# A change to a kernel

A Trainium2 kernel in raw Bass. Each change is traced through the code before it is run; then its result is given, and at the end why.

## The inputs

The reference program's inputs, by name, type and shape:

~~~text
x: float32 [1, 2048, 256]
ctx_1024: float32 [1, 1601, 256]
_lenS2: int32 [1]
L0_xattn_ln_g: float32 [256]
L0_xattn_ln_b: float32 [256]
L0_xattn_Wq: float32 [256, 1024]
L0_xattn_bq: float32 [1024]
L0_xattn_Wk: float32 [256, 1024]
L0_xattn_bk: float32 [1024]
L0_xattn_Wv: float32 [256, 1024]
L0_xattn_bv: float32 [1024]
L0_xattn_Wo: float32 [1024, 256]
L0_xattn_bo: float32 [256]
L0_ffn_gate_w: float32 [8, 256]
L0_ffn_w1: float32 [8, 512, 256]
L0_ffn_w2: float32 [8, 256, 512]
L0_ffn_w3: float32 [8, 512, 256]
~~~

## The kernel

This version passes the check below. Parts that the changes do not touch are left out, as marked.

~~~python
from contextlib import ExitStack
import concourse.bass as bass
from concourse import mybir
P = 128
F32 = mybir.dt.float32
BF16 = mybir.dt.bfloat16
I32 = mybir.dt.int32
U32 = mybir.dt.uint32
ALU = mybir.AluOpType
ACT = mybir.ActivationFunctionType
AX_X = mybir.AxisListType.X
S, D, H, HD = 2048, 256, 16, 64
L = 1601
E, FF = 8, 512
EPS = 1e-5
DT = D // P
KT = -(-L // P)
LP = KT * P
ST = S // P
PAIRS = H // 2
QC = 512
CH = S // QC
QT = QC // P
VW = 2 * HD + 1
BLOCKS = 2 * CH
LAG = 2
PRING = 4
QK_UNITS = 8
FT = FF // P
# ... lines 30 to 35 stand in the diff
    def __init__(self, kt):
        self.kt = kt
        self.gsize = [2] * (kt // 2) + [1] * (kt % 2)
        self.groups = len(self.gsize)
        self.pool_groups = (1, self.groups // 2 + 1)
# ... lines 41 to 52 left out
        self.block_parts = QT * len(self.parts)
        order = [m % self.groups for m in range(-2, self.groups - 2)]
# ... lines 55 to 61 left out
    def parts_of(self, s):
        i, m = divmod(s, self.groups)
        ahead, at = (2, m - self.groups + 2) if m >= self.groups - 2 else (1, m + 2)
        return [(i + ahead, n // len(self.parts), n % len(self.parts)) for n in self.parts_at[at]]
    def part_banks(self, qt, h):
        n = len(self.parts[h])
        first = (len(self.parts) * qt + h) % self.part_slots * n
        return range(first, first + n)
# ... lines 70 to 79 left out
    def unit_block(self, u):
        kind, c = divmod(u, 4)
        n = (QC, self.kc)[kind]
        return kind, slice(c * n, (c + 1) * n), n
def for_key_count(engine, length, program):
    count = engine.value_load(length)
    def choose(plans):
# ... lines 87 to 89 left out
        with engine.If(count <= plans[0] * P):
# ... lines 91 to 94 left out
def need(eng, sem, index, per, count, least=0):
    if isinstance(index, int):
        if per * index + count > 0:
            eng.wait_ge(sem, per * index + count)
    else:
        assert per * least + count > 0
        eng.wait_ge(sem, index * per + count)
def hi_half(ap):
# ... lines 103 to 110 stand in the diff
        def maker(stack):
            def sb(name, shape, dt=F32):
                return stack.enter_context(nc.sbuf_tensor(name, shape, dt))
            def pb(name, shape, dt=F32):
                return stack.enter_context(nc.psum_tensor(name, shape, dt))
            return sb, pb
# ... lines 117 to 123 stand in the diff
        wo_lo = sb("wo_lo", [P, H * HD // P, D], BF16)
        bob = sb("bob", [P, D])
        ident = cst[:, 0:P]
        rank8 = cst[:, P + KT:P + KT + 8]
        with ExitStack() as upto_attend:
            sb, _ = maker(upto_attend)
            XH = sb("XH", [P, DT, S], BF16)
            XL = sb("XL", [P, DT, S], BF16)
            CHI = sb("CHI", [P, DT, LP], BF16)
            CLO = sb("CLO", [P, DT, LP], BF16)
            ropeq = sb("ropeq", [P, 2, S])
            ropek = sb("ropek", [P, 2, LP])
            invalid = sb("invalid", [P, LP], BF16)
            validc = sb("validc", [P, KT])
# ... lines 138 to 141 left out
            wo32 = sb("wo32", [P, H * HD // P, D])
# ... lines 143 to 146 left out
def prepare(nc, sem, maker, have):
    x, ctx_in, length, g, b = (have[k] for k in ("x", "ctx_in", "length", "g", "b"))
    rope, keypos, consts, cst = (have[k] for k in ("rope", "keypos", "consts", "cst"))
    zeros = have["zeros"]
    wo, bo, w_pairs, b_pairs, bv_cols, wo32, bob = (have[k] for k in (
        "wo", "bo", "w_pairs", "b_pairs", "bv_cols", "wo32", "bob"))
    w32, w_hi, w_lo, bqk, w_loaded, w_hi_made, w_lo_made = (have[k] for k in (
        "w32", "w_hi", "w_lo", "bqk", "w_loaded", "w_hi_made", "w_lo_made"))
    XH, XL, CHI, CLO, ropeq, ropek, invalid, validc, ident_b, eps_col, ident = (have[k] for k in (
        "XH", "XL", "CHI", "CLO", "ropeq", "ropek", "invalid", "validc", "ident_b", "eps_col", "ident"))
    NT = KT + ST
    with ExitStack() as ctx:
        sb, pb = maker(ctx)
        Z = sb("Z", [P, NT, D])
        keyb = sb("keyb", [P, LP])
        valid = sb("valid", [P, LP])
        len_i = sb("len_i", [P, 1], I32)
# ... lines 164 to 167 left out
        rounds = [(0, KT), (KT, NT)]
# ... lines 169 to 180 left out
        bo_b = sb("bo_b", [P, D])
# ... lines 182 to 207 left out
        turns = [(CHI, CLO, d, t, min(4, KT - t), 0) for t in range(0, KT, 4) for d in range(DT)]
        turns += [(XH, XL, d, t, min(4, ST - t), KT) for t in range(0, ST, 4) for d in range(DT)]
        C_TURNS = sum(at == 0 for *_, at in turns)
        with nc.Block() as block:
            @block.sync
            def _(sp):
# ... lines 214 to 216 left out
                sp.dma_start(Z[0:L - full, KT - 1, :], ctx_in[0, full:L, :]).then_inc(ctx_loaded, 16)
                sp.dma_start(Z[:, KT:NT, :], x[0].rearrange("(t p) d -> p t d", p=P)).then_inc(x_loaded, 16)
# ... lines 219 to 225 left out
            def _(act):
                act.dma_start(cst[:], consts).then_inc(small_loaded, 16)
# ... lines 228 to 232 left out
                def root(r):
                    act.wait_ge(moments, r + 1)
                    gs = [n for n, group in enumerate(groups) if group[0] == r]
                    act.activation(std[:, gs[0]:gs[-1] + 1, :], mv[:, gs[0]:gs[-1] + 1, :, 1], ACT.Sqrt, scale=(1.0, 1.0 + EPS)[r],
                                   bias=(eps_col, eps2_col)[r][:]).then_inc(std_made, 1)
                def scale(n):
                    hi, lo, d, t, k, at = turns[n]
# ... lines 240 to 243 left out
                def high(n):
                    hi, lo, d, t, k, at = turns[n]
# ... lines 246 to 268 left out
            def _(dve):
                dve.memset(Z[:, KT - 1, :], 0.0).then_inc(tail_clear, 1)
                dve.memset(mv[:], 1.0).then_inc(len_made, 1)
                dve.memset(eps2_col[:], EPS * EPS)
                dve.memset(eps_col[:], EPS).then_inc(consts_made, 1)
# ... lines 274 to 290 left out
                def normalise(r):
                    for n, (rr, t, z) in enumerate(groups):
                        if rr == r:
                            for j in range(t, z):
                                ins = dve.tensor_scalar(Z[:, j, :], Z[:, j, :], mv[:, n, j - t, 0:1], rstd[:, n, j - t:j - t + 1],
                                                        ALU.subtract, ALU.mult)
                            ins.then_inc(x_normed, 1)
                def scale(n):
                    hi, lo, d, t, k, at = turns[n]
# ... lines 300 to 302 left out
                    dve.scalar_tensor_tensor(out=T32[:, n % NS, 0:k * P], in0=tp[n % NB][:, 0:k, :].rearrange("p k c -> p (k c)"),
                                             scalar=gb[:, 0, d:d + 1], in1=b_valid[:, d, t * P:(t + k) * P],
                                             op0=ALU.mult, op1=ALU.add).then_inc(scaled, 1)
                def low(n):
                    hi, lo, d, t, k, at = turns[n]
# ... lines 308 to 313 left out
                dve.tensor_copy(ident_b[:], ident)
                dve.tensor_copy(len_f[:], len_i[:]).then_inc(len_made, 1)
                dve.wait_ge(len_made, 2)
                dve.tensor_scalar(validc[:], cst[:, P:P + KT], len_f[:, 0:1], None, ALU.is_lt).then_inc(valid_cols, 1)
                reciprocals(0)
                dve.wait_ge(valid_cols, 1)
                by_key = rstd[:, 0:C_GROUPS, :].rearrange("p n t -> p (n t)")[:, 0:KT]
                dve.tensor_tensor(by_key, by_key, validc[:], ALU.mult).then_inc(valid_cols, 1)
                dve.wait_ge(valid_cols, 2)
                gs = slice(0, C_GROUPS)
                dve.scalar_tensor_tensor(out=shift[:], in0=mv[:, gs, :, 0], scalar=-1.0, in1=rstd[:, gs, :],
                                         op0=ALU.mult, op1=ALU.mult).then_inc(shift_made, 1)
# ... lines 326 to 339 left out
                for c in range(2):
                    dve.tensor_tensor(ropek[:, c, :], ropeq[:, c, 0:LP], valid[:], ALU.mult)
# ... lines 342 to 345 left out
                dve.tensor_tensor(bob[:], bias_bank[:, 0:D], bo_b[:], ALU.add)
            @block.gpsimd
            def _(pool):
                pool.memset(zeros[:], 0.0)
# ... lines 350 to 354 left out
            def _(pe):
                pe.wait_ge(small_loaded, 32)
                for n, (hi, lo, d, t, k, at) in enumerate(turns):
                    if at == 0:
# ... lines 359 to 363 left out
                    for j in range(k):
                        ins = pe.transpose(tp[n % NB][:, j, :], Z[:, at + t + j, d * P:(d + 1) * P], ident)
# ... lines 366 to 368 left out
                for j in range(J):
                    ins = pe.matmul(bias_bank[:, 0:D], bv[:, j:j + 1].to_broadcast([P, P]), wo32[:, j, :],
                                    start=j == 0, stop=j == J - 1)
                ins.then_inc(bias_ready, 1)
def attend(nc, sem, maker, have):
    XH, XL, CHI, CLO, ropeq, ropek, invalid, validc, ident_b = (have[k] for k in (
        "XH", "XL", "CHI", "CLO", "ropeq", "ropek", "invalid", "validc", "ident_b"))
    w_pairs, b_pairs, o_dram = (have[k] for k in ("w_pairs", "b_pairs", "o_dram"))
    w32, w_hi, w_lo, bqk, w_loaded, w_hi_made, w_lo_made = (have[k] for k in (
# ... lines 378 to 384 stand in the diff
        Q2 = [sb(f"Q2_{a}", [HD + 1, S], BF16) for a in range(2)]
        K1 = [sb(f"K1_{a}", [P, LP], BF16) for a in range(2)]
        K2 = [sb(f"K2_{a}", [HD + 1, LP], BF16) for a in range(2)]
        VV = [sb(f"VV_{a}", [P, KT, VW], BF16) for a in range(2)]
        next_hi = [sb("next_q_hi", [P, S], BF16), sb("next_k_hi", [P, LP], BF16)]
        next_lo = [sb("next_q_lo", [P, S], BF16), sb("next_k_lo", [P, LP], BF16)]
        next_v = sb("next_v", [P, 2, KT, VW], BF16)
        q32 = sb("q32", [P, 4, QC])
        q32s = sb("q32s", [P, 4, QC])
        by_cos = sb("by_cos", [P, 2, QC])
        by_sin = sb("by_sin", [P, QC])
        turned_raw = sb("turned_raw", [P, QC])
        turned = sb("turned", [P, 2, QC])
        key0 = sb("key0", [P, 1])
        prob = sb("prob", [P, PRING, 2, QC])
        prob_lo = sb("prob_lo", [P, PRING, 2, QC], BF16)
        part_max = sb("part_max", [P, 2, QT, 3])
        max_col = sb("max_col", [P, QT], BF16)
        o_raw = sb("o_raw", [P, 2, QT, HD + 1])
        rden = sb("rden", [P, 2, QT])
        o_out = sb("o_out", [P, 2, QT, HD])
        sc = [pb(f"sc{i}", [P, QC]) for i in range(2)]
# ... lines 407 to 433 left out
        def set_of(block_):
            return block_ // CH % 2, block_ % CH
        def body(program, loop_engine):
            for p in range(PAIRS):
                program(p, p == PAIRS - 1)
        with nc.Block() as block:
            @block.tensor
            def _(pe):
                def program(pl):
                    def project(pair, u, least=0):
# ... lines 444 to 451 left out
                        if u < QK_UNITS:
                            kind, cols, n = pl.unit_block(u)
                            hi, lo = ((XH, XL), (CHI, CLO))[kind]
                            steps = [(w, z, d) for d in range(DT) for w, z in ((w_hi, hi), (w_hi, lo), (w_lo, hi))]
                            for j, (w, z, d) in enumerate(steps):
                                ins = pe.matmul(pj[:, 0:n], w[:, kind, d, :], z[:, d, cols], start=j == 0, stop=j == len(steps) - 1)
# ... lines 458 to 464 left out
                    def scores(p, s):
                        i, m = divmod(s, pl.groups)
                        a, c = set_of(i)
                        q = slice(c * QC, (c + 1) * QC)
# ... lines 469 to 516 left out
                    def slot(p, s, last):
# ... lines 518 to 535 left out
                    pe.sem_inc(pv_done, PRING)
# ... lines 537 to 549 left out
            def _(act):
                def program(pl):
                    def load_weights(pair, least=0):
                        need(act, w_lo_made, pair, 1, 0, least)
                        act.dma_start(w32[:], w_pairs[bass.ds(pair, 1)].rearrange("a p k c n -> p (a k) c n")).then_inc(w_loaded, 16)
                        need(act, cos_done, pair, QK_UNITS, 0, least)
                        act.dma_start(bqk[:], b_pairs[bass.ds(pair, 1)].rearrange("a p k -> p (a k)")).then_inc(w_loaded, 16)
# ... lines 557 to 560 left out
                    def evacuate(pair, u, least=0):
                        kind, cols, n = pl.unit_block(u)
                        need(act, pj_ready, pair, pl.units, u + 1, least)
                        need(act, swapped[u % 4], pair, 64 * 2, 64 * (u // 4), least)
                        act.activation(q32[:, u % 4, 0:n], pj[:, 0:n], ACT.Identity,
                                       bias=bqk[:, kind:kind + 1]).then_inc(pj_read_act, 1)
                    def qk_hi(pair, u, least=0):
                        kind, cols, n = pl.unit_block(u)
# ... lines 569 to 572 left out
                        act.activation(next_hi[kind][:, cols], turned[:, u % 2, 0:n], ACT.Copy).then_inc(qk_hi_made, 1)
# ... lines 574 to 600 left out
                    def max_row(p, b_):
                        a, c = set_of(b_)
                        need(act, row_ready, p, BLOCKS, b_ + 1)
                        act.activation(Q2[a][HD:HD + 1, c * QC:(c + 1) * QC], mx[0:1, 0, :], ACT.Copy, scale=-1.0).then_inc(row_made, 1)
                    def slot(p, s, last):
# ... lines 606 to 623 left out
                    act.sem_inc(exp_done, 2)
                    act.sem_inc(o_copied, 2)
# ... lines 626 to 638 left out
            def _(dve):
                def program(pl):
                    def cosines(pair, u, least=0):
                        kind, cols, n = pl.unit_block(u)
                        need(dve, pj_read_act, pair, QK_UNITS, u + 1, least)
                        dve.sem_inc(cos_seen, 1)
                        need(dve, turn_done, pair, QK_UNITS, u - 1, least)
                        dve.scalar_tensor_tensor(out=by_cos[:, u % 2, 0:n], in0=pj[:, 0:n], scalar=bqk[:, kind:kind + 1],
                                                 in1=(ropeq, ropek)[kind][:, 0, cols], op0=ALU.add, op1=ALU.mult).then_inc(cos_done, 1)
                    def first_key(pair, least=0):
# ... lines 649 to 651 left out
                        dve.tensor_tensor(key0[:], by_cos[:, 0, 0:1], by_sin[:, 0:1], ALU.add).then_inc(key0_made, 1)
                    def turn(pair, u, least=0):
                        kind, cols, n = pl.unit_block(u)
                        if kind == 0:
# ... lines 656 to 658 left out
                            dve.tensor_tensor(turned[:, u % 2, 0:n], by_cos[:, u % 2, 0:n], by_sin[:, 0:n], ALU.add).then_inc(turn_done, 1)
# ... lines 660 to 663 left out
                        dve.scalar_tensor_tensor(out=turned[:, u % 2, 0:n], in0=invalid[:, cols], scalar=key0[:, 0:1],
                                                 in1=turned_raw[:, 0:n], op0=ALU.mult, op1=ALU.add).then_inc(turn_done, 1)
                    def v_lo(pair, v, least=0):
                        ts = pl.v_tiles(v)
                        need(dve, v_hi_made, pair, pl.v_units, v + 1, least)
                        for a in range(2):
                            ins = dve.tensor_tensor(next_v[:, a, ts[0]:ts[-1] + 1, 0:HD],
# ... lines 671 to 689 left out
                    def slot(p, s, last):
# ... lines 691 to 715 left out
                    dve.sem_inc(part_read, pl.part_slots)
# ... lines 717 to 738 left out
            def _(pool):
                def program(pl):
# ... lines 741 to 743 left out
                    def sines(pair, u, least=0):
                        kind, cols, n = pl.unit_block(u)
                        need(pool, swapped[u % 4], pair, 64 * 2, 64 * (u // 4 + 1), least)
                        need(pool, turn_done, pair, QK_UNITS, u, least)
                        pool.tensor_tensor(by_sin[:, 0:n], q32s[:, u % 4, 0:n], (ropeq, ropek)[kind][:, 1, cols], ALU.mult).then_inc(sin_done, 1)
                    def sums(pair, u, least=0):
                        kind, cols, n = pl.unit_block(u)
                        need(pool, sin_done, pair, QK_UNITS, u + 1, least)
                        pool.sem_inc(sum_seen, 1)
                        need(pool, cos_done, pair, QK_UNITS, u + 1, least)
                        pool.tensor_tensor(turned_raw[:, 0:n], by_cos[:, u % 2, 0:n], by_sin[:, 0:n], ALU.add).then_inc(sum_made, 1)
                    def qk_lo(pair, u, least=0):
                        kind, cols, n = pl.unit_block(u)
                        need(pool, qk_hi_made, pair, QK_UNITS, u + 1, least)
                        pool.tensor_tensor(next_lo[kind][:, cols], turned[:, u % 2, 0:n], next_hi[kind][:, cols],
# ... lines 759 to 771 left out
                    def output(p, i):
                        need(pool, rden_made, p, BLOCKS, i + 1)
                        need(pool, o_stored[i % 2], p, 16 * BLOCKS // 2, 16 * (i // 2 + 1))
                        pool.tensor_tensor(o_out[:, i % 2, :, :], o_raw[:, i % 2, :, 0:HD], rden[:, i % 2, :].unsqueeze(2).to_broadcast([P, QT, HD]),
                                           ALU.mult).then_inc(o_made, 1)
                    def slot(p, s, last):
# ... lines 778 to 782 left out
                    def pair(p, last):
                        for s in range(LAG, BLOCKS * pl.groups + LAG):
                            slot(p, s, last)
# ... lines 786 to 791 left out
                    pool.sem_inc(o_made, 2)
# ... lines 793 to 802 left out
                    for s in range(LAG):
                        slot(0, s, False)
# ... lines 805 to 807 left out
            def _(sp):
                def program(pl):
                    def swap(pair, u, least=0):
                        kind, cols, n = pl.unit_block(u)
# ... lines 812 to 827 left out
                        sp.dma_start(K1[a][HD:P, 0:n], next_lo[1][r, 0:n]).then_inc(k_loaded[a], 16)
                        sp.dma_start(K2[a][0:HD, 0:n], next_hi[1][r, 0:n]).then_inc(k_loaded[a], 16)
                    def load_v(pair, a):
                        need(sp, v_lo_made, pair, pl.v_units, pl.v_units, 0 if isinstance(pair, int) else 1)
                        sp.dma_start(VV[a][:, 0:pl.kt, :], next_v[:, a, 0:pl.kt, :]).then_inc(v_loaded[a], 16)
# ... lines 833 to 841 stand in the diff
                        rows = o_dram[c * QC:(c + 1) * QC, :].rearrange("(t p) d -> p t d", p=P)
                        sp.dma_start(rows[:, :, bass.ds(p * P + a * HD, HD)], o_out[:, i % 2, :, :]).then_inc(o_stored[i % 2], 16)
                    def pair(p, last):
                        for s in range(LAG, BLOCKS * pl.groups + LAG):
                            if s % pl.groups == 1 and s > pl.groups:
                                store(p, s // pl.groups - 1)
# ... lines 848 to 864 left out
                    for i in range(2):
                        sp.sem_inc(o_stored[i], 16)
# ... lines 867 to 873 left out
                    body(pair, sp)
                    for i in range(2):
                        sp.wait_ge(o_stored[i], 16 + 16 * PAIRS * BLOCKS // 2)
                for_key_count(sp, length, program)
# ... lines 878 to 897 stand in the diff
    J = H * HD // P
    with ExitStack() as ctx:
        sb, pb = maker(ctx)
        o_in = sb("o_in", [P, 2, J * P])
# ... lines 902 to 908 left out
        normed = sb("normed2", [P, 2, D])
# ... lines 910 to 917 left out
        x_in_loaded = [sem(f"x_in_loaded{c}") for c in range(CH)]
# ... lines 919 to 930 left out
        with nc.Block() as block:
            @block.sync
            def _(sp):
                for t in range(ST):
                    if t >= 2:
                        sp.wait_ge(ot_ready, t - 1)
                    sp.dma_start(o_in[:, t % 2, :], o_dram[t * P:(t + 1) * P, :]).then_inc(o_loaded[t % 2], 16)
            @block.scalar
            def _(act):
                def load_x(c):
                    act.dma_start(x1[:, c * QT:(c + 1) * QT, :],
                                  x[0, c * QC:(c + 1) * QC, :].rearrange("(t p) d -> p t d", p=P)).then_inc(x_in_loaded[c], 16)
                load_x(0)
                act.dma_start(gate_sb[:], gate).then_inc(gate_loaded, 16)
# ... lines 945 to 948 left out
                for step in range(STEPS):
# ... lines 950 to 956 left out
                    if 0 <= t < ST:
                        act.wait_ge(mv_made, t + 1)
                        act.activation(std[:, t % 2:t % 2 + 1], mv[:, t % 2, 1:2], ACT.Sqrt, bias=eps_col[:]).then_inc(sd_made, 1)
                    t = step - 4
                    if 0 <= t < ST:
# ... lines 962 to 965 left out
                        act.activation(yrows[:, t, 0:D], normed[:, t % 2, :], ACT.Copy).then_inc(y_hi_made, 1)
# ... lines 967 to 974 left out
                    if step % QT == 0 and step // QT + 1 < CH:
                        load_x(step // QT + 1)
            @block.gpsimd
            def _(pool):
                for step in range(STEPS):
# ... lines 980 to 982 left out
                        pool.tensor_tensor(half(we_lo, n), we32[:, n % WS, :], half(we_hi, n), ALU.subtract).then_inc(we_lo_made, 1)
                    t = step - 4
                    if 0 <= t < ST:
                        pool.wait_ge(y_hi_made, t + 1)
# ... lines 987 to 992 stand in the diff
                        if t % QT == 0:
                            dve.wait_ge(x_in_loaded[t // QT], 16)
                        dve.tensor_tensor(x1[:, t, :], x1[:, t, :], bob[:], ALU.add).then_inc(bias_added, 1)
                        dve.wait_ge(bias_added, t + 1)
                        dve.wait_ge(wp_ready, t + 1)
                        dve.tensor_tensor(x1[:, t, :], wp[t % 2][:, 0:D], x1[:, t, :], ALU.add).then_inc(x1_made, 1)
                        dve.wait_ge(x1_made, t + 1)
                        dve.bn_stats(stats[:, t % 2, :], x1[:, t, :]).then_inc(st_made, 1)
# ... lines 1001 to 1008 left out
                    if 0 <= t < ST:
# ... lines 1010 to 1015 left out
                        dve.tensor_scalar(normed[:, t % 2, :], x1[:, t, :], mv[:, t % 2, 0:1], rstd[:, t % 2:t % 2 + 1],
                                          ALU.subtract, ALU.mult).then_inc(nm_made, 1)
                    t = step - 5
                    if 0 <= t < ST:
                        dve.wait_ge(gp_ready, t + 1)
                        dve.tensor_copy(logits[:, t, :], gp[:, 0:E]).then_inc(gp_read, 1)
            @block.tensor
            def _(pe):
                for step in range(STEPS):
                    t = step
                    if t < ST:
# ... lines 1027 to 1029 left out
                        for j in range(J):
                            ins = pe.transpose(ot[t % 2][:, j // 4, j % 4, :], o_in[:, t % 2, j * P:(j + 1) * P], ident)
                        ins.then_inc(ot_ready, 1)
                    t = step - 1
                    if 0 <= t < ST:
# ... lines 1035 to 1038 left out
                        for n, (z, w, j) in enumerate(steps):
                            ins = pe.matmul(wp[t % 2][:, 0:D], z[:, t % 2, j, :], w[:, j, :], start=n == 0, stop=n == len(steps) - 1)
                        ins.then_inc(wp_ready, 1)
                    t = step - 4
                    if 0 <= t < ST:
# ... lines 1044 to 1046 left out
                        for d in range(DT):
                            ins = pe.transpose(yt[:, d, :], normed[:, t % 2, d * P:(d + 1) * P], ident)
                        ins.then_inc(yt_ready, 1)
                    t = step - 5
                    if 0 <= t < ST:
                        pe.wait_ge(yf_made, t + 1)
                        if t == 0:
                            pe.wait_ge(gate_loaded, 16)
                        else:
                            pe.wait_ge(gp_read, t)
                        for d in range(DT):
                            ins = pe.matmul(gp[:, 0:E], YF[:, t % 2, d, :], gate_sb[:, d, :], start=d == 0, stop=d == DT - 1)
# ... lines 1059 to 1065 stand in the diff
    multiples = cst[:, at + P + E * E:at + P + E * E + ST]
    tile_numbers = cst[:, at + P + E * E + ST:at + P + E * E + ST + MT]
    W3, W2 = DT * FF, 2 * DT * FF
    TURN = 6
    TURNS = (MT - 2) // TURN - 1
    COLS = -(-MT // TURN) * TURN
    with ExitStack() as ctx:
        sb, pb = maker(ctx)
# ... lines 1074 to 1080 left out
        count = sb("count", [P, E])
# ... lines 1082 to 1086 left out
        slot = sb("slot", [P, 2, ST], U32)
# ... lines 1088 to 1090 left out
        ended = sb("ended", [1, MT, E])
        owner_f = sb("owner_f", [1, 2, MT])
        owner = sb("owner", [1, MT], I32)
        scatter_f = sb("scatter_f", [1, 2, MT])
        scatters = sb("scatters", [1, MT], I32)
# ... lines 1096 to 1109 stand in the diff
        pxt = pb("pxt", [P, 2, DT, P], BF16)
        pht = [pb(f"pht{i}", [P, 2, FT, P], BF16) for i in range(2)]
        py = [pb(f"py{i}", [P, 512]) for i in range(2)]
        pc = pb("pc", [P, 512])
        routed, picked, exp_made, chosen_made, counted, slots_made, owner_made, stores_made = (sem(n) for n in (
            "routed", "picked", "exp_made", "chosen_made", "counted", "slots_made", "owner_made", "stores_made"))
        scattered_low, scattered_high = sem("scattered_low"), sem("scattered_high")
        rows_placed = sem("rows_placed")
        load_turn = sem("load_turn")
        x_tile = [sem(f"x_tile{i}") for i in range(TURN)]
        xt_ready, xt_made = sem("xt_ready"), sem("xt_made")
        up1_ready, up3_ready = sem("up1_ready"), sem("up3_ready")
        silu_made = sem("silu_made")
        hid_made = sem("hid_made")
        hid_lo_made = sem("hid_lo_made")
        ht_ready = sem("ht_ready")
        ht_hi_made, ht_lo_made = sem("ht_hi_made"), sem("ht_lo_made")
# ... lines 1127 to 1134 stand in the diff
        def body(program, engine):
            program(0, range(1, MT), True)
        with nc.Block() as block:
            @block.sync
            def _(sp):
# ... lines 1140 to 1164 stand in the diff
                                 x1[:, c * QT:(c + 1) * QT, :]).then_inc(stored, 16)
                sp.wait_ge(stored, 16 * CH)
            @block.scalar
            def _(act):
                def silu(i, q=0):
                    need(act, up1_ready, q, TURN, i + 1)
                    need(act, hid_made, q, TURN, i)
                    act.activation(act_s[:, i % 2, :], p1[:], ACT.Silu).then_inc(silu_made, 1)
                def results(i, q=0):
                    need(act, ht_ready, q, TURN, i + 1)
# ... lines 1175 to 1181 stand in the diff
                        silu(j, q)
                        results(j - 1, q)
                act.sem_inc(y_made, 2)
                act.sem_inc(ht_hi_made, 1)
                act.wait_ge(routed, 1)
                act.activation(ew[:, 0, :], top[:, 2, :], ACT.Exp).then_inc(exp_made, 1)
                silu(0)
                body(turn, act)
# ... lines 1190 to 1220 stand in the diff
                def then(ins):
                    chain[0] += 1
                    ins.then_inc(picked, 1)
                    dve.wait_ge(picked, chain[0])
                def choose():
                    ranks = rank8.unsqueeze(1).to_broadcast([P, ST, E])
                    left = logits
                    for k in range(2):
                        def wide(row):
                            return top[:, row, :].unsqueeze(2).to_broadcast([P, ST, E])
                        then(dve.tensor_reduce(top[:, k, :], left[:], AX_X, ALU.max))
                        then(dve.tensor_tensor(g8[0][:], left[:], wide(k), ALU.is_ge))
                        then(dve.tensor_tensor(g8[1][:], g8[0][:], ranks, ALU.mult))
                        then(dve.tensor_reduce(top[:, 3, :], g8[1][:], AX_X, ALU.max))
                        then(dve.tensor_tensor(pick[k][:], g8[1][:], wide(3), ALU.is_equal))
                        if k == 0:
                            then(dve.scalar_tensor_tensor(out=g8[2][:], in0=pick[0][:], scalar=-3e38, in1=logits[:],
                                                          op0=ALU.mult, op1=ALU.add))
                            left = g8[2]
                    dve.tensor_tensor(chosen[:], pick[0][:], pick[1][:], ALU.add).then_inc(chosen_made, 1)
                    dve.tensor_tensor(top[:, 2, :], top[:, 1, :], top[:, 0, :], ALU.subtract).then_inc(routed, 1)
                def place():
                    dve.wait_ge(counted, 1)
                    then(dve.tensor_copy(count[:], py[0][:, 0:E]))
                    then(dve.tensor_tensor(filled[:], count[:].unsqueeze(2).to_broadcast([P, E, ST]),
                                           multiples.unsqueeze(1).to_broadcast([P, E, ST]), ALU.is_gt))
                    then(dve.tensor_reduce(tiles[:, 0, :], filled[:], AX_X, ALU.add))
                    then(dve.tensor_tensor(tri[:], tiles[:, 0, :].unsqueeze(1).to_broadcast([P, E, E]),
                                           experts_before.rearrange("p (a b) -> p a b", b=E), ALU.mult))
                    then(dve.tensor_reduce(tiles[:, 1, :], tri[:], AX_X, ALU.add))
                    then(dve.tensor_scalar(tiles[:, 3, :], tiles[:, 1, :], float(P), None, ALU.mult))
                    then(dve.tensor_tensor(slot_of[:], pc[:, 0:ST * E].rearrange("p (t e) -> p t e", e=E),
                                           tiles[:, 3, :].unsqueeze(1).to_broadcast([P, ST, E]), ALU.add))
                    for k in range(2):
                        then(dve.tensor_tensor(g8[k][:], slot_of[:], pick[k][:], ALU.mult))
                        then(dve.tensor_reduce(slot_f[:, k, :], g8[k][:], AX_X, ALU.add))
                    then(dve.tensor_tensor(slot_f[:, 2, :], slot_f[:, 0, :], slot_f[:, 1, :], ALU.min))
                    then(dve.tensor_tensor(slot_f[:, 3, :], slot_f[:, 0, :], slot_f[:, 1, :], ALU.max))
                    dve.tensor_copy(slot[:], slot_f[:, 2:4, :]).then_inc(slots_made, 1)
                    then(dve.tensor_tensor(tiles[:, 2, :], tiles[:, 1, :], tiles[:, 0, :], ALU.add))
                    then(dve.tensor_tensor(ended[:], tile_numbers[0:1, :].unsqueeze(2).to_broadcast([1, MT, E]),
                                           tiles[0:1, 2, :].unsqueeze(1).to_broadcast([1, MT, E]), ALU.is_ge))
                    then(dve.tensor_reduce(owner_f[:, 0, :], ended[:], AX_X, ALU.add))
                    then(dve.tensor_scalar(owner_f[:, 1, :], owner_f[:, 0, :], float(E - 1), None, ALU.min))
                    then(dve.tensor_copy(owner[:], owner_f[:, 1, :]))
                    then(dve.tensor_scalar(scatter_f[:, 0, :], tile_numbers[0:1, :], tiles[0:1, 2, 0:1], None, ALU.is_ge))
                    then(dve.tensor_scalar(scatter_f[:, 1, :], scatter_f[:, 0, :], 1.0, None, ALU.add))
                    dve.tensor_copy(scatters[:], scatter_f[:, 1, :]).then_inc(owner_made, 1)
                    for k in range(2):
# ... lines 1270 to 1276 stand in the diff
                    then(dve.tensor_scalar(ew[:, 1, :], ew[:, 0, :], 1.0, None, ALU.add))
                    then(dve.reciprocal(ew[:, 2, :], ew[:, 1, :]))
                    then(dve.tensor_tensor(ew[:, 3, :], ew[:, 0, :], ew[:, 2, :], ALU.mult))
                    then(dve.tensor_tensor(first_low[:, 0, :], slot_f[:, 0, :], slot_f[:, 1, :], ALU.is_lt))
                    then(dve.tensor_tensor(first_low[:, 1, :], slot_f[:, 0, :], slot_f[:, 1, :], ALU.is_gt))
                    for k in range(2):
                        for m in range(2):
                            then(dve.tensor_tensor(ew_part[:, 2 * k + m, :], ew[:, 2 + m, :], first_low[:, (k + m) % 2, :], ALU.mult))
                        then(dve.tensor_tensor(ew_by[:, k, :], ew_part[:, 2 * k, :], ew_part[:, 2 * k + 1, :], ALU.add))
# ... lines 1286 to 1288 left out
                def hidden(i, q=0):
                    need(dve, silu_made, q, TURN, i + 1)
                    need(dve, up3_ready, q, TURN, i + 1)
                    dve.tensor_tensor(hid[:, i % 2, :], act_s[:, i % 2, :], p3[:], ALU.mult).then_inc(hid_made, 1)
# ... lines 1293 to 1307 left out
                dve.sem_inc(hid_made, 1)
                dve.sem_inc(ht_lo_made, 1)
# ... lines 1310 to 1313 left out
                place()
                weights()
                turn_x(0)
                hidden(0)
                turn_x(1)
# ... lines 1319 to 1331 stand in the diff
            def _(pe):
                def turn_x(i, q=0):
                    need(pe, x_tile[i % TURN], q, 16, 16 * (i // TURN + 1))
                    need(pe, xt_made, q, TURN, i)
                    for h in range(2):
                        for d in range(DT):
                            ins = pe.transpose(pxt[:, h, d, :], x_in[:, i % TURN, (h * DT + d) * P:(h * DT + d + 1) * P], ident_b[:])
                    ins.then_inc(xt_ready, 1)
                def up(expert, which, i, q=0):
# ... lines 1341 to 1346 left out
                    for n, (h, w, d) in enumerate(steps):
                        at = which * W3 + d * FF
                        ins = pe.matmul((p1, p3)[which][:], xT[:, i % 2, h, d, :],
                                        w[:, bass.ds(expert, 1), at:at + FF].rearrange("p a c -> p (a c)"),
                                        start=n == 0, stop=n == len(steps) - 1)
                    ins.then_inc((up1_ready, up3_ready)[which], 1)
                def turn_hidden(i, q=0):
# ... lines 1354 to 1356 left out
                    for f in range(FT):
                        pe.transpose(pht[0][:, 0, f, :], hi_half(hid[:, i % 2, :])[:, 2 * f * P + 1:2 * (f + 1) * P:2], ident_b[:])
                    for f in range(FT):
                        ins = pe.transpose(pht[1][:, 0, f, :], hid_lo[:, i % 2, f * P:(f + 1) * P], ident_b[:])
                    ins.then_inc(ht_ready, 1)
                def down(expert, i, q=0):
                    need(pe, ht_hi_made, q, TURN, i + 1 + 1)
                    need(pe, ht_lo_made, q, TURN, i + 1 + 1)
                    need(pe, y_made, q, TURN, i + 1)
                    for f in range(FT):
                        for n, (h, w) in enumerate(((0, we_hi), (0, we_lo), (1, we_hi))):
                            at = W2 + f * D
                            ins = pe.matmul(py[i % 2][:, 0:D], hT[:, i % 2, h, f, :],
                                            w[:, bass.ds(expert, 1), at:at + D].rearrange("p a c -> p (a c)"),
                                            start=f == 0 and n == 0, stop=f == FT - 1 and n == 2)
                    ins.then_inc(down_ready, 1)
                def turn(q, tiles_, last):
                    def owner_of(j):
                        return pe.value_load(owner[0:1, bass.ds(q * TURN + j, 1)], min_val=0, max_val=E - 1)
# ... lines 1376 to 1385 left out
                pe.sem_inc(down_ready, 2)
                pe.wait_ge(chosen_made, 1)
                pe.matmul(pc[:, 0:ST * E], before_b[:], chosen[:].rearrange("p t e -> p (t e)"), start=True, stop=False)
                for t in range(ST - 1):
                    pe.matmul(pc[:, (t + 1) * E:ST * E], ones_b[:], chosen[:, t:t + 1, :].to_broadcast([P, ST - 1 - t, E]),
# ... lines 1391 to 1395 left out
                first = pe.value_load(owner[0:1, 0:1], min_val=0, max_val=E - 1)
                turn_x(0)
                up(first, 0, 0)
                up(first, 1, 0)
                turn_x(1)
                body(turn, pe)
                turn_hidden(MT - 1)
                down(pe.value_load(owner[0:1, MT - 1:MT], min_val=0, max_val=E - 1), MT - 1)
_INS = ["x", "ctx_1024", "_lenS2", "L0_xattn_ln_g", "L0_xattn_ln_b", "w_pairs", "b_pairs", "bv_cols", "L0_xattn_Wo",
        "L0_xattn_bo", "gate", "w_exp", "rope", "keypos", "consts"]
def kernel(**inputs):
# ... lines 1407 to 1410 left out
    order = np.concatenate([np.arange(0, HD, 2), np.arange(1, HD, 2)])
    cols = (np.arange(H)[:, None] * HD + order[None, :]).reshape(-1)
    def by_pair(w):
        return w.reshape(DT, P, PAIRS, P).transpose(2, 1, 0, 3)
    a["w_pairs"] = np.stack([by_pair(a["L0_xattn_Wq"][:, cols]), by_pair(a["L0_xattn_Wk"][:, cols]),
                             by_pair(a["L0_xattn_Wv"])], axis=2)
    a["b_pairs"] = np.stack([a["L0_xattn_bq"][cols].reshape(PAIRS, P), a["L0_xattn_bk"][cols].reshape(PAIRS, P)], axis=2)
    a["bv_cols"] = a["L0_xattn_bv"].reshape(PAIRS, P).T
    a["gate"] = a["L0_ffn_gate_w"].T.reshape(DT, P, E).transpose(1, 0, 2)
# ... lines 1420 to 1446 left out
~~~

## The check

Each version is built for the chip and then run in the instruction-level simulator with its race detector on. The run must end, and the outputs must be finite and agree with the reference within bounds. A version can fail by a data race, a semaphore race, a deadlock, NaN or inf, wrong values, a read of memory that it has not written, or a refusal by the build. The simulator fills memory that was never written with NaN and refuses most reads of bytes that still belong to an earlier tile.

## Change 1, to the kernel above

~~~diff
--- before.py
+++ after.py
@@ -30,6 +30,7 @@
 WC = 2 * DT * FF + FT * D
 MT = (2 * S + E * (P - 1)) // P
 KEY_TILES = (10, 11, 12, 13)
+RW = 2 * D + 2
 CLEAR_ROWS = -(-MT // (PAIRS - 1)) * P
 CLEAR_STEP = (MT * P - CLEAR_ROWS) // (PAIRS - 2)
 class Plan:
@@ -103,8 +104,8 @@
     return ap.bitcast(BF16)
 def build(nc, x, ctx_in, length, g, b, w_pairs, b_pairs, bv_cols, wo, bo, gate, w_exp, rope, keypos, consts, out):
     o_dram = nc.dram_tensor("attention_out", [S, H * HD], F32, kind="Internal").ap()
-    x_slots = nc.dram_tensor("expert_inputs", [MT * P, 2 * D], BF16, kind="Internal").ap()
-    y_slots = nc.dram_tensor("expert_outputs", [MT * P, D], F32, kind="Internal").ap()
+    x_slots = nc.dram_tensor("expert_inputs", [MT * P, RW], BF16, kind="Internal").ap()
+    y_rows = nc.dram_tensor("expert_outputs", [1 + 2 * S, D], F32, kind="Internal").ap()
     with ExitStack() as whole:
         def sem(name):
             return whole.enter_context(nc.semaphore(name))
@@ -117,7 +118,7 @@
         sb, _ = maker(whole)
         cst = sb("cst", [P, 2 * P + KT + E + E * E + ST + MT])
         zeroed = sem("slots_zeroed")
-        zeros = sb("zeros", [P, 2 * D], BF16)
+        zeros = sb("zeros", [P, RW], BF16)
         ident_b = sb("ident_b", [P, P], BF16)
         eps_col = sb("eps_col", [P, 1])
         wo_hi = sb("wo_hi", [P, H * HD // P, D], BF16)
@@ -378,7 +379,7 @@
         "w32", "w_hi", "w_lo", "bqk", "w_loaded", "w_hi_made", "w_lo_made"))
     length = have["length"].unsqueeze(0)
     wo32, wo_hi, wo_lo = (have[k] for k in ("wo32", "wo_hi", "wo_lo"))
-    x_slots, y_slots, zeros, zeroed = (have[k] for k in ("x_slots", "y_slots", "zeros", "zeroed"))
+    x_slots, zeros, zeroed = (have[k] for k in ("x_slots", "zeros", "zeroed"))
     with ExitStack() as ctx:
         sb, pb = maker(ctx)
         Q1 = [sb(f"Q1_{a}", [P, S], BF16) for a in range(2)]
@@ -833,9 +834,7 @@
                     def clear(p):
                         some = bass.ds(p * CLEAR_STEP, CLEAR_ROWS)
                         sp.dma_start(x_slots[some, :].rearrange("(t p) c -> p t c", p=P),
-                                     zeros[:].unsqueeze(1).to_broadcast([P, CLEAR_ROWS // P, 2 * D])).then_inc(zeroed, 16)
-                        sp.dma_start(y_slots[some, :].rearrange("(t p) c -> p t c", p=P),
-                                     zeros[:].bitcast(F32).unsqueeze(1).to_broadcast([P, CLEAR_ROWS // P, D])).then_inc(zeroed, 16)
+                                     zeros[:].unsqueeze(1).to_broadcast([P, CLEAR_ROWS // P, RW])).then_inc(zeroed, 16)
                     def store(p, i):
                         a, c = set_of(i)
                         need(sp, o_made, p, BLOCKS, i + 1 + 2)
@@ -878,20 +877,22 @@
 def experts(nc, sem, maker, have):
     x, gate, w_exp, o_dram, out, wo_hi, wo_lo, bob = (have[k] for k in (
         "x", "gate", "w_exp", "o_dram", "out", "wo_hi", "wo_lo", "bob"))
-    ident, ident_b, eps_col, rank8, cst, x_slots, y_slots, zeroed = (have[k] for k in (
-        "ident", "ident_b", "eps_col", "rank8", "cst", "x_slots", "y_slots", "zeroed"))
+    ident, ident_b, eps_col, rank8, cst, x_slots, y_rows, zeroed = (have[k] for k in (
+        "ident", "ident_b", "eps_col", "rank8", "cst", "x_slots", "y_rows", "zeroed"))
     with ExitStack() as both:
         sb, _ = maker(both)
         x1 = sb("x1", [P, ST, D])
-        yrows = sb("yrows", [P, ST, 2 * D], BF16)
+        yrows = sb("yrows", [P, ST, RW], BF16)
         we_hi = sb("we_hi", [P, E, WC], BF16)
         we_lo = sb("we_lo", [P, E, WC], BF16)
         logits = sb("logits", [P, ST, E])
         project_out(nc, sem, maker, locals())
         mixture(nc, sem, maker, locals())
 def project_out(nc, sem, maker, have):
-    x, gate, o_dram, ident, eps_col, x1, yrows, logits = (have[k] for k in (
-        "x", "gate", "o_dram", "ident", "eps_col", "x1", "yrows", "logits"))
+    x, gate, o_dram, ident, eps_col, x1, yrows, logits, cst = (have[k] for k in (
+        "x", "gate", "o_dram", "ident", "eps_col", "x1", "yrows", "logits", "cst"))
+    at = 2 * P + KT + E + E * E
+    first_row, partition = cst[:, at:at + ST], cst[:, P:P + 1]
     w_exp, we_hi, we_lo = (have[k] for k in ("w_exp", "we_hi", "we_lo"))
     HALF = WC // 2
     wo_hi, wo_lo, bob = (have[k] for k in ("wo_hi", "wo_lo", "bob"))
@@ -987,6 +988,8 @@
                         pool.tensor_tensor(yrows[:, t, D:2 * D], normed[:, t % 2, :], yrows[:, t, 0:D], ALU.subtract).then_inc(y_lo_made, 1)
             @block.vector
             def _(dve):
+                ids = yrows[:].rearrange("p t c -> p (t c)").bitcast(I32).rearrange("p (t c) -> p t c", c=RW // 2)
+                dve.tensor_scalar(ids[:, :, D], first_row, partition, 1.0, ALU.add, ALU.add)
                 for step in range(STEPS):
                     t = step - 2
                     if 0 <= t < ST:
@@ -1059,7 +1062,7 @@
                         ins.then_inc(gp_ready, 1)
 def mixture(nc, sem, maker, have):
     out, x1, yrows, we_hi, we_lo, logits = (have[k] for k in ("out", "x1", "yrows", "we_hi", "we_lo", "logits"))
-    cst, rank8, ident_b, x_slots, y_slots, zeroed = (have[k] for k in ("cst", "rank8", "ident_b", "x_slots", "y_slots", "zeroed"))
+    cst, rank8, ident_b, x_slots, y_rows, zeroed = (have[k] for k in ("cst", "rank8", "ident_b", "x_slots", "y_rows", "zeroed"))
     at = P + KT + E
     rows_before = cst[:, at:at + P]
     experts_before = cst[:, at + P:at + P + E * E]
@@ -1096,14 +1099,14 @@
         below_f = sb("below_f", [1, 2, COLS])
         stores_f = sb("stores_f", [1, 2, 2, TURN])
         stores = sb("stores", [1, 2, TURN], I32)
-        x_in = sb("x_in", [P, TURN, 2 * D], BF16)
+        x_in = sb("x_in", [P, TURN, RW], BF16)
         xT = sb("xT", [P, 2, 2, DT, P], BF16)
         act_s = sb("act_s", [P, 2, FF])
         hid = sb("hid", [P, 2, FF])
         hid_lo = sb("hid_lo", [P, 2, FF], BF16)
         hT = sb("hT", [P, 2, 2, FT, P], BF16)
         y_out = sb("y_out", [P, TURN, D])
-        y_low = yrows[:].rearrange("p t c -> p (t c)").bitcast(F32).rearrange("p (t d) -> p t d", d=D)
+        y_low = yrows[:].rearrange("p t c -> p (t c)").bitcast(F32)[:, 0:ST * D].rearrange("p (t d) -> p t d", d=D)
         y_high = sb("y_high", [P, ST, D])
         p1 = pb("p1", [P, FF])
         p3 = pb("p3", [P, FF])
@@ -1127,8 +1130,9 @@
         down_ready = sem("down_ready")
         y_made = sem("y_made")
         y_stored = [sem(f"y_stored{i}") for i in range(TURN)]
-        low_gathered = sem("low_gathered")
-        high_gathered = [sem(f"high_gathered{c}") for c in range(CH)]
+        high_ids_made = sem("high_ids_made")
+        low_loaded = [sem(f"low_loaded{c}") for c in range(CH)]
+        high_loaded = [sem(f"high_loaded{c}") for c in range(CH)]
         stores_seen = sem("stores_seen")
         weighted = sem("weighted")
         stored = sem("stored")
@@ -1140,25 +1144,33 @@
                 def load(i, q=0):
                     if not isinstance(q, int) or i >= TURN:
                         need(sp, xt_ready, q, TURN, i - TURN + 1)
+                        sp.wait_ge(y_stored[i % TURN], 16 * (i // TURN))
                     sp.sem_inc(load_turn, 1)
                     sp.wait_ge(rows_placed, sp.value_load(scatters[0:1, bass.ds(q * TURN + i, 1)], min_val=1, max_val=2))
                     sp.dma_start(x_in[:, i % TURN, :], x_slots[bass.ds((q * TURN + i) * P, P), :]).then_inc(x_tile[i % TURN], 16)
-                def store(i, q=0):
-                    need(sp, y_made, q, TURN, i + 1 + 2)
-                    sp.dma_start(y_slots[bass.ds((q * TURN + i) * P, P), :], y_out[:, i % TURN, :]).then_inc(y_stored[i % TURN], 16)
+                def wait_stores(k):
+                    for i in range(TURN):
+                        count = sp.value_load(stores[0:1, k, i:i + 1], min_val=16, max_val=16 * MT)
+                        sp.wait_ge(y_stored[i], count)
+                        sp.sem_inc(stores_seen, 1)
+                def load_rows(into, first, loaded):
+                    for c in range(CH):
+                        sp.dma_start(into[:, c * QT:(c + 1) * QT, :],
+                                     y_rows[first + c * QC:first + (c + 1) * QC, :].rearrange("(t p) d -> p t d", p=P)).then_inc(loaded[c], 16)
                 def turn(q, tiles_, last):
                     for j in tiles_:
                         if not last or j + TURN < tiles_.stop:
                             load(j + TURN, q)
-                        store(j - 1, q)
-                for i in range(TURN):
-                    sp.sem_inc(y_stored[i], 16)
                 sp.wait_ge(owner_made, 1)
                 sp.wait_ge(scattered_low, 16 * ST)
                 for i in range(TURN + 1):
                     load(i)
                 body(turn, sp)
-                store(MT - 1)
+                sp.wait_ge(stores_made, 1)
+                wait_stores(0)
+                load_rows(y_low, 1, low_loaded)
+                wait_stores(1)
+                load_rows(y_high, 1 + S, high_loaded)
                 for c in range(CH):
                     sp.wait_ge(weighted, ST + QT * (c + 1))
                     sp.dma_start(out[0, c * QC:(c + 1) * QC, :].rearrange("(t p) d -> p t d", p=P),
@@ -1175,7 +1187,7 @@
                     need(act, down_ready, q, TURN, i + 1)
                     act.activation(hT[:, i % 2, 0, :, :], pht[0][:, 0, :, :], ACT.Copy).then_inc(ht_hi_made, 1)
                     need(act, down_ready, q, TURN, i + 1 + 2)
-                    need(act, y_stored[i % TURN], q, 16, 16 * (i // TURN) + 16)
+                    need(act, y_stored[i % TURN], q, 16, 16 * (i // TURN))
                     act.activation(y_out[:, i % TURN, :], py[i % 2][:, 0:D], ACT.Copy).then_inc(y_made, 1)
                 def turn(q, tiles_, last):
                     for j in tiles_:
@@ -1190,31 +1202,29 @@
                 results(MT - 1)
             @block.gpsimd
             def _(pool):
-                def gather(into, k, t, done):
-                    pool.indirect_dma_start(into[:, t, :], None, y_slots,
-                                            bass.IndirectOffsetOnAxis(slot[:, k, t:t + 1], 0)).then_inc(done, 16)
-                def wait_stores(k):
-                    for i in range(TURN):
-                        count = pool.value_load(stores[0:1, k, i:i + 1], min_val=16, max_val=16 * MT)
-                        pool.wait_ge(y_stored[i], count)
-                        pool.sem_inc(stores_seen, 1)
+                def store(i):
+                    pool.wait_ge(x_tile[i % TURN], 16 * (i // TURN + 1))
+                    pool.wait_ge(y_made, i + 1 + 2)
+                    ids = x_in[:, i % TURN, :].bitcast(I32)[:, D:D + 1]
+                    pool.indirect_dma_start(y_rows, bass.IndirectOffsetOnAxis(ids, 0),
+                                            y_out[:, i % TURN, :], None).then_inc(y_stored[i % TURN], 16)
                 pool.sem_inc(rows_placed, 1)
-                pool.wait_ge(zeroed, 32 * (PAIRS - 1))
+                pool.wait_ge(zeroed, 16 * (PAIRS - 1))
                 pool.wait_ge(slots_made, 1)
                 for k in range(2):
+                    if k == 1:
+                        pool.wait_ge(scattered_low, 16 * ST)
+                        ids = yrows[:].rearrange("p t c -> p (t c)").bitcast(I32).rearrange("p (t c) -> p t c", c=RW // 2)[:, :, D]
+                        pool.tensor_scalar(ids, ids, float(S), None, ALU.add).then_inc(high_ids_made, 1)
+                        pool.wait_ge(high_ids_made, 1)
                     for t in range(ST):
                         pool.indirect_dma_start(x_slots, bass.IndirectOffsetOnAxis(slot[:, k, t:t + 1], 0),
                                                 yrows[:, t, :], None).then_inc((scattered_low, scattered_high)[k], 16)
                 pool.wait_ge(scattered_high, 16 * ST)
                 pool.sem_inc(rows_placed, 1)
-                pool.wait_ge(stores_made, 1)
                 pool.wait_ge(scattered_low, 16 * ST)
-                wait_stores(0)
-                for t in range(ST):
-                    gather(y_low, 0, t, low_gathered)
-                wait_stores(1)
-                for t in range(ST):
-                    gather(y_high, 1, t, high_gathered[t // QT])
+                for i in range(MT):
+                    store(i)
             @block.vector
             def _(dve):
                 chain = [0]
@@ -1270,7 +1280,7 @@
                         then(dve.tensor_scalar(below_f[:, k, 0:MT], tile_numbers[0:1, :], tiles[0:1, 2, E - 2 + k:E - 1 + k], None,
                                                ALU.is_lt))
                     then(dve.tensor_reduce(stores_f[:, 0, :, :], below_f[:].rearrange("p k (a b) -> p k b a", b=TURN), AX_X, ALU.add))
-                    then(dve.tensor_scalar(stores_f[:, 1, :, :], stores_f[:, 0, :, :], 16.0, 16.0, ALU.mult, ALU.add))
+                    then(dve.tensor_scalar(stores_f[:, 1, :, :], stores_f[:, 0, :, :], 16.0, None, ALU.mult))
                     dve.tensor_copy(stores[:], stores_f[:, 1, :, :]).then_inc(stores_made, 1)
                 def weights():
                     dve.wait_ge(exp_made, 1)
@@ -1319,13 +1329,12 @@
                 low(0)
                 body(turn, dve)
                 turn_low(MT - 1)
-                dve.wait_ge(low_gathered, 16 * ST)
                 for k, y in enumerate((y_low, y_high)):
                     for t in range(ST):
+                        if t % QT == 0:
+                            dve.wait_ge((low_loaded, high_loaded)[k][t // QT], 16)
                         if k == 1:
                             dve.wait_ge(weighted, t + 1)
-                            if t % QT == 0:
-                                dve.wait_ge(high_gathered[t // QT], 16 * QT)
                         dve.scalar_tensor_tensor(out=x1[:, t, :], in0=y[:, t, :], scalar=ew_by[:, k, t:t + 1],
                                                  in1=x1[:, t, :], op0=ALU.mult, op1=ALU.add).then_inc(weighted, 1)
             @block.tensor
~~~

### Trace

1. Hunks in order.
 - Constants: `RW = 2 * D + 2` = 514.
 - `build`: `x_slots` becomes [MT*P, 514] BF16; `y_slots` becomes `y_rows` [1+2*S, D]; `zeros` gets 514 columns.
 - `attend`/`clear`: one DMA instead of two per call on `zeroed`.
 - `experts`/`project_out`: `yrows` widened; `cst` unpacked; `first_row` and `partition` sliced.
 - `project_out` DVE: row numbers written as int32 in `ids[:, :, D]`.
 - `mixture` tensors: `x_in` widened; `y_low` cut to `0:ST*D`; the gather semaphores are replaced by `low_loaded`, `high_loaded`, `high_ids_made`.
 - SP: `load` waits on `y_stored`; `store` leaves, `wait_stores` and `load_rows` arrive; the pre-increments of `y_stored` go.
 - ACT: the `y_stored` count loses 16.
 - Pool: indirect stores replace gathers; the ids are raised by S.
 - DVE: `stores` loses its +16; the final loop waits per chunk.

2. Sizes. MT = (4096 + 8*127)//128 = 39, so there are 4992 slots and 896 pads. CLEAR_ROWS = 6*128 = 768 and CLEAR_STEP = 4224//6 = 704; calls 0..6 cover 0..4991. `zeroed` was raised by 32 per call and is now raised by 16; the wait went from `32 * (PAIRS - 1)` to `16 * (PAIRS - 1)`. `pool.memset(zeros[:], 0.0)` covers the new columns. SBUF growth is 64 bytes for `yrows`, 24 for `x_in` and 4 for `zeros`, which is small.

3. Do the ids name the right rows? `yrows` has 16*514 BF16 = 4112 int32, split as 16 x 257; index D = 256 is BF16 columns 512 and 513. ACT writes 0:256 and Pool 256:512, so the bytes are disjoint. `first_row` starts at 2P+KT+E+E*E, the same columns as `multiples` (P+KT+E plus P+E*E), which `count > multiples` uses as 0, 128, ... . `partition` is the first key-number column, used in `cst[:, P:P + KT]` against the length; column 0 is p. The id is 1+128t+p. `x1` is loaded by "(t p) d -> p t d" and so is `load_rows` from row 1. Agreement holds. The operands are [P,16] fp32, a [P,1] fp32 scalar and an immediate; the Trainium skill allows a pointer scalar with an fp32 immediate. Values to 4097 are exact in fp32.

4. Who orders that DVE write? ACT's `yrows[:, t, 0:D]` comes from `normed`, made by a later DVE instruction, so even a coarse view of the stride is ordered. The readers are in the next block. As BF16 the ids have halves no larger than 0x1001, which is neither NaN nor inf.

5. High ids. Pool waits `scattered_low, 16 * ST`, so the first sixteen scatters have finished reading. It then runs `pool.tensor_scalar(ids, ids, float(S), None, ALU.add)` and waits `high_ids_made` before the second sixteen. The operands are SBUF, int32, 4-byte aligned (stride 1028). Pool computes these in fp32, exact here. Ids become 2049..4096, matching `1 + S` as first row.

6. Startup of `load`. SP issues 0..5 freely. load(6) waits `xt_ready` 1 and now `y_stored[0]` >= 16, that is, store(0). Could that be a cycle? Store(0) needs `x_tile[0]` >= 16 and `y_made` >= 3; ACT adds 2 and results(0) adds one. PE's down for tile 0 needs x tiles of the next few numbers only, already issued by loads 1..5. Pool reaches store(0) after `zeroed`, `slots_made` and both scatters, none of which wait on SP's loads. `stores_made` moved to SP after its loop and comes from DVE's routing work. No cycle. Middle: load(20) waits `y_stored[2]` >= 48, stores 2, 8 and 14; store(14) needs tile 14, far behind load 20. Last: j = 32 gives load(38), `y_stored[2]` >= 96, store 32. All 39 loads are issued.

7. Slot reuse. Store(i) reads ids from `x_in[:, i % 6]` and data from `y_out[:, i % 6]`. load(i+6) waits `y_stored`, so the ids are not overwritten early, and `x_tile` cannot rise past Pool's wait. ACT's wait is now 16*(i//6): at i = 5 the count is 0 and `need` skips it; at i = 6 it is 16, one finished store. With the pre-increment gone this is the same condition as before. Per semaphore only one store is in flight, because store(i+6) needs load(i+6), so a count of 16 per store means full landing.

8. `wait_stores`. `stores` is now 16 times the number of tiles below the end of expert 6 (k=0) or 7 (k=1), per residue. Is `min_val=16` still true? All 2048 low slots lie in experts 0..6, at least 16 tiles, so every residue has at least 2. Low rows are written only by those tiles, since a token's lower slot is never in expert 7. Every row 1..4096 is written once before it is loaded.

9. `y_low` overlays `yrows`. Are the high scatters done reading when SP writes it? Expert 0 has at most 16 tiles, so from tile 16 on `scatters` is 2, and SP has waited `rows_placed` >= 2, which Pool gives after `scattered_high, 16 * ST`. Ordered. DVE waits `low_loaded[c]` or `high_loaded[c]` at 16, one DMA each, then adds in turn with `weighted`. `out` waits are unchanged.

10. Pads. A cleared slot has id 0, so its row goes to `y_rows` row 0. One DMA then names row 0 up to 128 times. The Trainium skill warns that repeated destination indices keep only one writer's data; row 0 is never loaded (the first loaded row is 1), so values do not suffer.

11. Are stores of different tiles ordered on row 0? Store(i+1) does not wait for store(i), and the DMA page says the same queue does not order writes. Any two stores with pads within three tiles, and consecutive tail tiles beyond the last expert, both write row 0. That is an unordered write-write overlap in DRAM if indirect targets are tracked by actual index and same-queue writes are reported. Evidence on tolerance: `clear(p)` and `clear(p+1)` overlap by 64 rows of `x_slots` on SP, with no wait on `zeroed` in the printed body, though the lines that call `clear` are left out. The 32 scatters to `x_slots` are also unordered on one queue, but with unique rows. This stays open, and no value depends on it.

12. Do stores race with the loads? Low loads read 1..2048 while expert 7's stores may be in flight to rows 2049..4096 or 0: disjoint. A tracker taking each scatter as the whole tensor would also object to expert 0's `x_slots` loads beside the high scatter, a pattern already in the passing version.

13. Weighing. Shapes, counts, reuse and ordering close. The only open place is the multiply written dump row 0, harmless in value and only a possible race report. The riskiest access that closes is the id read from `x_in` by the indirect store, closed by `sp.wait_ge(y_stored[i % TURN], 16 * (i // TURN))`. The forecast is a pass, with a data race on row 0 as the main alternative.

Verdict before the run: it passes the check (chance of passing: 70 in 100).

### Result

The version failed with a data race.

~~~text
RaceCondition: Single-core race (core 0)
WRITE(expert_outputs) without proper synchronization with prior op WRITE(expert_outputs) that updates y_stored4 to 80, but this WRITE only waited on y_stored4 >= 64. Both are SDMA packets (numbered per (queue, engine) ring, over the whole run, in the order their producers registered them): prior is packets on SWDGE queue 0 (qPoolDynamic) engines 8,9,10,11,12,13,14,15 (#60 on engine 0); current is packets on SWDGE queue 0 (qPoolDynamic) engines 12,13,14,15 (#62 on engine 0): the two DMAs spray these bytes over their engines differently (or the simulator does not know which engine moves which by [cut]
Prior Instruction I-89620 :  PL DMACopy out=[dt.float32@expert_outputs_set:[[256, 4097], [1, 256]]] in=[dt.float32@y_out_set+1024:[[1536, 128], [1, 256]], dt.int32@x_in_set+1284:[[1542, 128], [1, 1]], R[Pool_last_index_89618]] queue=qPoolDynamic mode=Copy oob_is_err=True cce_op=AluOpType.bypass single_packet=False ant_dge_precooked=False  update:S[y_stored4]+=16
Current Instruction I-89630 :  PL DMACopy out=[dt.float32@expert_outputs_set:[[256, 4097], [1, 256]]] in=[dt.float32@y_out_set:[[1536, 128], [1, 256]], dt.int32@x_in_set+256:[[1542, 128], [1, 1]], R[Pool_last_index_89628]] queue=qPoolDynamic mode=Copy oob_is_err=True cce_op=AluOpType.bypass single_packet=False ant_dge_precooked=False  update:S[y_stored0]+=16
~~~

## Trying a fix

Step 11 found it. Prior raises y_stored4 to 80, store(28); current, raising y_stored0, is store(30), and knows only y_stored4 >= 64, from load(28). Both can write `expert_outputs` row 0. Each store must wait for its predecessor; the message's tail is cut.

~~~diff
--- before.py
+++ after.py
@@ -1206,4 +1206,6 @@
                     pool.wait_ge(x_tile[i % TURN], 16 * (i // TURN + 1))
                     pool.wait_ge(y_made, i + 1 + 2)
+                    if i > 0:
+                        pool.wait_ge(y_stored[(i - 1) % TURN], 16 * ((i - 1) // TURN + 1))
                     ids = x_in[:, i % TURN, :].bitcast(I32)[:, D:D + 1]
                     pool.indirect_dma_start(y_rows, bass.IndirectOffsetOnAxis(ids, 0),
~~~

store(30) now waits y_stored5 >= 80 for store(29), which waited y_stored4 >= 80 for store(28), so the chain orders every pair. The awaited store is always issued earlier on Pool, so no cycle forms, and each count is exact. Repeated zeros within one store remain; earlier padded stores seemingly drew no report. The final loads of `y_rows`, not yet proven by a run, are the main remaining risk. Chance of passing: 85 in 100.

The patched version passed the check.

The run confirms that the chain orders the stores for the check; it was not run on a chip. The patch cures the fault. It gives up all overlap between stores, including those without pads, though which tiles hold pads is known only at run time. "Each store must wait for its predecessor" is too strong: dump rows that no two unordered stores share would also remove the overlap between stores, though no run tried them. Zeros repeated within one store stay as they were.

## Why change 1 failed

The rule is from the DMA page of the Trainium skill: being on one queue does not order the writes of two DMAs; a wait for the full completion count of the first does. Before the change `y_slots[bass.ds((q * TURN + i) * P, P), :]` gave each store its own block. `load_rows` starts at rows 1 and `1 + S`, so row 0 is never read: a chip's output would not change, and only the checker objects.

The trace in hindsight. Step 11 left the shared row "open", and step 13 then forecast a pass because it was "harmless in value". The check lists a data race as a failure in itself, whatever reads the bytes.

The evidence of tolerance was weak: `clear(p)` and `clear(p+1)` do overlap by 64 rows, but the calls and any waits between them were not known. The 32 scatters to `x_slots` have unique rows, so they could show nothing about a shared row; nor are all 32 unordered in the changed code, where Pool waits `scattered_low, 16 * ST` between the two sixteens.

The printed code sufficed: there are pads (4992 slots for 4096 rows), all pads have id 0, and the `y_stored` waits that a store inherits through the loads concern stores four or more tiles back, not the three just before it. The other counts, among them load(20) at 48, load(38) at 96 and the `stores` minimum, hold on recount, and the patched version passed with them unchanged.

To carry over. When a direct store becomes an indirect one with a dump row for padding, treat that row as shared by all the DMAs that can hit it, and look for a completion wait, direct or through a chain, between each pair, even if nothing ever reads the row; otherwise give them different rows.
